# A change to a kernel

A Trainium2 kernel in raw Bass. Each change is traced through the code before it is run; then its result is given, and at the end why.

## The inputs

The reference program's inputs, by name, type and shape:

~~~text
x: float32 [16, 256, 256]
ctx_1024: float32 [16, 120, 256]
L0_attn_qkv_w: float32 [256, 768]
L0_attn_qkv_b: float32 [768]
L0_attn_gate_w: float32 [256, 256]
L0_attn_gate_b: float32 [256]
L0_attn_ln_g: float32 [256]
L0_attn_ln_b: float32 [256]
L0_xattn_Wq: float32 [256, 256]
L0_xattn_bq: float32 [256]
L0_xattn_Wk: float32 [256, 256]
L0_xattn_bk: float32 [256]
L0_xattn_Wv: float32 [256, 256]
L0_xattn_bv: float32 [256]
L0_xattn_Wo: float32 [256, 256]
L0_xattn_bo: float32 [256]
L0_ffn_gate_w: float32 [8, 256]
L0_ffn_w1: float32 [8, 256, 256]
L0_ffn_w2: float32 [8, 256, 256]
L0_ffn_w3: float32 [8, 256, 256]
L0_ffn_w1s: float32 [1, 256, 256]
L0_ffn_w2s: float32 [1, 256, 256]
L0_ffn_w3s: float32 [1, 256, 256]
~~~

## The kernel

This version passes the check below. Parts that the changes do not touch are left out, as marked.

~~~python
from contextlib import ExitStack
import concourse.bass as bass
from concourse import mybir
P = 128
ALU = mybir.AluOpType
ACT = mybir.ActivationFunctionType
AX = mybir.AxisListType
F32 = mybir.dt.float32
BF16 = mybir.dt.bfloat16
I32 = mybir.dt.int32
U32 = mybir.dt.uint32
LN_EPS = 1e-5
DEN_EPS = 1e-6
TOP_K = 2
# ... lines 15 to 38 left out
):
    B, T, D = x.shape
    S = ctx_mem.shape[1]
    E = w13.shape[0]
    HEADS = 16
    HD = D // HEADS
    KC = D // P
    TT = T // P
    NT = B * TT
    HC = P // HD
    QH = HC // 2
    UNITS = TT * KC * 2
# ... lines 51 to 60 stand in the diff
        def sem(name):
            return ctx.enter_context(nc.semaphore(name))
        banks = [ctx.enter_context(nc.psum_tensor(f"bank{i}", [P, 512], F32)) for i in range(8)]
        A, BB, C, DD, EE, FF, GG, HH = banks
        def half(bank):
            return bank[:].rearrange("p (a n) -> p a n", a=2)
# ... lines 67 to 70 left out
        wv_sb = sb("wv_sb", [P, KC, D])
# ... lines 72 to 77 stand in the diff
        bv_row = sb("bv_row", [P, D])
# ... lines 79 to 82 left out
        before = sb("before", [P, P], BF16)
        ones_b = sb("ones_b", [P, P], BF16)
        head_mask = sb("head_mask", [P, HC])
# ... lines 86 to 96 stand in the diff
        rstd1 = sb("rstd1", [P, TT])
        z1 = sb("z1", [P, TT, D])
        xn_t = sb("xn_t", [P, KC, T])
        th = sb("th", [P, KC, T])
        gate = sb("gate", [P, KC, T])
        kg = sb("kg", [P, KC, T])
        kg1 = sb("kg1", [P, KC, T])
        ek = sb("ek", [P, KC, T])
        eq = sb("eq", [P, KC, T])
        q1 = sb("q1", [P, KC, T])
        q_t, k_t = q1, kg1
# ... lines 108 to 114 left out
        k_blk = sb("k_blk", [P, KC, HC, S])
# ... lines 116 to 120 left out
        z2 = sb("z2", [P, TT, D])
        z2_t = sb("z2_t", [P, KC, T])
        q2_t = sb("q2_t", [P, KC, T])
        mx = sb("mx", [P, 2, QH])
# ... lines 125 to 132 stand in the diff
        var3 = sb("var3", [P, TT])
        rstd3 = sb("rstd3", [P, TT])
        z3 = sb("z3", [P, TT, D])
# ... lines 136 to 144 left out
        score = sb("score", [P, TT, TOP_K])
        pick = sb("pick", [P, TT, TOP_K, E])
        pick_b = sb("pick_b", [P, TT, E], BF16)
# ... lines 148 to 155 stand in the diff
        cnt = sb("cnt", [P, E])
        tiles_i = sb("tiles_i", [P, E], I32)
        tiles = sb("tiles", [P, E])
        tile_end = sb("tile_end", [P, E])
        coef = sb("coef", [P, E])
        iota_t = sb("iota_t", [1, EXPERT_TILES])
        tile_e = sb("tile_e", [1, EXPERT_TILES])
# ... lines 163 to 185 stand in the diff
            sem(n) for n in ("stats1_s", "mv1_s", "var1_s", "rstd1_s", "z1_s", "z1t_p", "xnt_s"))
        gate_p, k_p, q_p, v_p, sc_p, av_p = (sem(n) for n in ("gate_p", "k_p", "q_p", "v_p", "sc_p", "av_p"))
        th_s, gate_s, kg_s, kg1_s, ek_s, q1_s, qt_s, kt_s, v_s, at_s, den_s, rden_s, x2_s = (
            sem(n) for n in ("th_s", "gate_s", "kg_s", "kg1_s", "ek_s", "q1_s", "qt_s", "kt_s", "v_s", "at_s", "den_s",
                             "rden_s", "x2_s"))
        ctxt_p, k2_p, v2_p, z2t_p, q2_p, s_p, pt_p, o_p, den2_p, y_p = (
            sem(n) for n in ("ctxt_p", "k2_p", "v2_p", "z2t_p", "q2_p", "s_p", "pt_p", "o_p", "den2_p", "y_p"))
# ... lines 193 to 195 left out
        max_s, sub_s, exp_s, pt_s, rec_s, ot_s, xb_s, x3_s = (
            sem(n) for n in ("max_s", "sub_s", "exp_s", "pt_s", "rec_s", "ot_s", "xb_s", "x3_s"))
        stats3_s, mv3_s, var3_s, rstd3_s, z3_s, z3t_p, x3t_s, lgt_p, lgt_s, lg_p, lg_s = (
            sem(n) for n in ("stats3_s", "mv3_s", "var3_s", "rstd3_s", "z3_s", "z3t_p", "x3t_s", "lgt_p", "lgt_s",
                             "lg_p", "lg_s"))
        top_s, topi_s, topf_s, diff_s, ediff_s, esum_s, erec_s, score_s, pick_s, pickb_s, rank_p = (
            sem(n) for n in ("top_s", "topi_s", "topf_s", "diff_s", "ediff_s", "esum_s", "erec_s", "score_s", "pick_s",
                             "pickb_s", "rank_p"))
        posx_s, base_s, posm_s, posf_s, pos_s, xs_s, scattered = (
# ... lines 205 to 221 stand in the diff
        vectors = (ln_g, ln_b, b_qkv[0:D], b_qkv[D:2 * D], b_gate, bq, bk)
# ... lines 223 to 226 left out
        def after(eng, s, count):
            if not isinstance(count, int) or count > 0:
                eng.wait_ge(s, count)
        def apart(eng):
            eng.nop(nofuse=True)
        @block.sync
        def _(sp):
            sp.dma_start(x_all[:, 0:TT, :], x_v[0]).then_inc(x_in, 16)
# ... lines 235 to 267 stand in the diff
                with nc.allow_non_contiguous_dma(reason="channels onto partitions, once"):
                    act.dma_start(cols[:, i, :], v.rearrange("(c p) -> p c", p=P)).then_inc(cols_in, 16)
# ... lines 270 to 275 stand in the diff
                act.wait_ge(z1t_p, b + 1)
# ... lines 277 to 316 left out
            def q2_scale(b):
                act.wait_ge(q2_p, b + 1)
                after(act, s_p, UNITS * b)
                for c in range(KC):
                    i = act.activation(q2_t[:, c, :], half(DD)[:, c, :], ACT.Identity, bias=cols2[:, 2, c:c + 1],
                                       scale=SCALE)
# ... lines 323 to 326 left out
            def p_copy(b, u):
                j, h0 = (u // 2) % 2, (u // 4) * HC + (u % 2) * QH
                act.wait_ge(pt_p, UNITS * b + u + 1)
                if u == 0:
                    after(act, o_p, b)
                bank = (GG, HH)[u % 2]
                act.copy(p_t[:, h0:h0 + QH, j * P:(j + 1) * P],
# ... lines 334 to 352 stand in the diff
                for u in range(UNITS + 1):
                    if has2 and u < UNITS:
                        soft_exp(j, u)
                    if has1 and u == 0:
                        gate_tanh(i)
                    if has1 and u == 1:
                        k2_bias(i)
                    if has1 and u == 3:
                        q_exp(i)
                    if has3 and u == 5:
                        x3_copy(l)
                    if has2 and 1 <= u < UNITS:
                        p_copy(j, u - 1)
                    if has1 and u == 1:
                        k_exp(i)
                    if more1 and u == 6:
                        norm_t(i + 1)
                if has1:
                    z2_copy(i)
                if has3:
# ... lines 373 to 393 stand in the diff
                after(act, eu_s, n - 1)
                act.activation(eth[:, s, :], (C, DD)[s][:, 0:D], ACT.Tanh, scale=0.5).then_inc(eth_s, 1)
            def tile_copy_h(n, s):
                act.wait_ge(eht_p, n + 1)
# ... lines 398 to 408 stand in the diff
            tile_step(0, 0)
            tile_step(1, 1)
            with act.Fori(1, EXPERT_TILES // 2 - 1) as m:
                n = 2 * m
                tile_step(n, 0)
# ... lines 414 to 426 stand in the diff
            g.memset(ident[:], 1.0)
# ... lines 428 to 430 left out
            g.memset(head_mask[:], 1.0)
# ... lines 432 to 438 stand in the diff
            g.iota(iota_t[:], [[1, EXPERT_TILES]], base=0, channel_multiplier=0,
# ... lines 440 to 445 stand in the diff
                g.affine_select(out=causal3[:, d], in_=causal3[:, d], compare_op=ALU.is_ge, fill=0.0, base=0,
                                pattern=[[1, P]], channel_multiplier=-1)
# ... lines 448 to 451 left out
            g.affine_select(out=head_mask[:], in_=head_mask[:], compare_op=ALU.is_ge, fill=0.0, base=0,
                            pattern=[[-HD, HC]], channel_multiplier=1).then_inc(zeroed, 1)
            pool.wait_ge(zeroed, 2)
# ... lines 455 to 461 stand in the diff
            g.tensor_scalar(cols2[:, 1, :], cols[:, BG, :], 0.5, None, ALU.mult).then_inc(cols_ready, 1)
            g.tensor_scalar(cols2[:, 2, :], cols[:, BQ2, :], SCALE, None, ALU.mult).then_inc(cols_ready, 1)
            def rstd(b, mv, mv_s, var, var_s, out_, out_s, twice, readers):
                pool.wait_ge(mv_s, b + 1)
                apart(pool)
                scale, offset = (1.0 + LN_EPS, LN_EPS * LN_EPS) if twice else (1.0, LN_EPS)
# ... lines 468 to 471 left out
            def k_blocks(b, c):
                pool.wait_ge(k2_s, b + 1)
                after(pool, s_p, UNITS * b - UNITS // KC * (KC - 1 - c))
                g.tensor_tensor(k_blk[:, c], k2[:, c:c + 1, :].to_broadcast([P, HC, S]),
                                head_mask[:].rearrange("p (h a) -> p h a", a=1).to_broadcast([P, HC, S]),
                                ALU.mult).then_inc(kblk_s, 1)
            def residual_bias(b):
                pool.wait_ge(x2_s, b + 1)
                pool.wait_ge(z2_s, b + 1)
                x2 = x_all[:, bass.ds(b * TT, TT), :]
# ... lines 482 to 488 stand in the diff
                for j in range(TT):
                    for k in range(TOP_K):
# ... lines 491 to 497 stand in the diff
                if has2:
                    residual_bias(j)
                if has3:
                    rstd(l, mv3, mv3_s, var3, var3_s, rstd3, rstd3_s, False, z3_s)
                if has1:
                    k_blocks(i, 0)
# ... lines 504 to 554 stand in the diff
                for m in range(KC):
# ... lines 556 to 559 left out
            def project_rows(bank, src, w, c0):
                for j in range(TT):
                    for c in range(KC):
                        i = pe.matmul(half(bank)[:, j, :], src[:, c, j * P:(j + 1) * P], w[:, c, c0:c0 + D],
                                      start=(c == 0), stop=(c == KC - 1))
                return i
# ... lines 566 to 600 left out
            def values(b):
# ... lines 602 to 607 stand in the diff
                pe.matmul(A[:, 0:D + 1], at[:, 2, :], v_ext[:, 1, :], start=False, stop=True).then_inc(av_p, 1)
# ... lines 609 to 627 left out
            def q2_proj(b):
                pe.wait_ge(z2t_s, b + 1)
                pe.wait_ge(x2_s, b + 1)
                project(DD, wq_sb, 0, z2_t).then_inc(q2_p, 1)
            def head_scores(b, u):
                c, j, h0 = u // 4, (u // 2) % 2, (u % 2) * QH
                if u == 0:
                    pe.wait_ge(q2t_s, b + 1)
# ... lines 636 to 641 stand in the diff
                pe.wait_ge(exp_s, UNITS * b + u + 1)
                after(pe, pt_s, UNITS * b + u - 1)
                bank = (GG, HH)[u % 2]
# ... lines 645 to 647 left out
            def head_values(b):
                pe.wait_ge(vpad_s, b + 1)
# ... lines 650 to 655 stand in the diff
                    for c in range(KC):
# ... lines 657 to 663 left out
            def out_proj(b):
                pe.wait_ge(ot_s, b + 1)
                project_rows(C, o_t, wo_sb, 0).then_inc(y_p, 1)
            def z3_turn(b):
                pe.wait_ge(z3_s, b + 1)
                turn_tiles(C, z3).then_inc(z3t_p, 1)
# ... lines 670 to 676 stand in the diff
                pe.wait_ge(lgt_s, b + 1)
                apart(pe)
# ... lines 679 to 681 left out
            def ranks(b):
                pe.wait_ge(pickb_s, b + 1)
                pe.wait_ge(lg_s, b + 1)
                pe.matmul(C[:, 0:E], before[:], pick_b[:, 0, :], start=True, stop=True)
                pe.matmul(C[:, E:2 * E], before[:], pick_b[:, 1, :], start=True, stop=False)
# ... lines 687 to 693 stand in the diff
                if has1:
# ... lines 695 to 697 left out
                for u in range(UNITS + 1):
# ... lines 699 to 712 left out
                    if has3 and u == 2:
# ... lines 714 to 719 stand in the diff
                        values(i)
                    if has3 and u == 6:
# ... lines 722 to 726 left out
                if has1:
# ... lines 728 to 752 stand in the diff
                for c in range(KC):
                    i = pe.transpose((A, BB)[s][:, c * P:(c + 1) * P], xe[:, s, c * P:(c + 1) * P], ident[:])
                i.then_inc(xet_p, 1)
            def tile_up(n, s):
                e = nc.tensor.value_load(tab_e[0:1, bass.ds(n, 1)], min_val=0, max_val=E - 1)
                pe.wait_ge(xet_s, n + 1)
                after(pe, eh_s, n - 1)
                for c in range(KC):
                    i = pe.matmul((C, DD)[s][:], xe_t[:, s, c, :], w13_sb[:, bass.ds(e, 1), c, :].squeeze(1),
                                  start=(c == 0), stop=(c == KC - 1))
                i.then_inc(h_p, 1)
            def tile_turn_h(n, s):
# ... lines 765 to 768 left out
                i.then_inc(eht_p, 1)
            def tile_down(n, s):
                e = nc.tensor.value_load(tab_e[0:1, bass.ds(n, 1)], min_val=0, max_val=E - 1)
                pe.wait_ge(eht_s, n + 1)
                after(pe, ey_s, n - 1)
                for c in range(KC):
# ... lines 775 to 791 stand in the diff
                tile_step(n, 0)
# ... lines 793 to 817 stand in the diff
                after(dve, readers, b)
                apart(dve)
# ... lines 820 to 891 left out
            def v_place(b):
                dve.wait_ge(v2_p, b + 1)
                after(dve, o_p, b)
                src = BB[0:S, 0:D].rearrange("s (g e d) -> s g e d", e=2, d=HD)
# ... lines 896 to 900 left out
            def soft_shift(b, u):
                bank = (EE, FF)[u % 2][:, 0:QH * S].rearrange("p (h s) -> p h s", h=QH)
# ... lines 903 to 970 left out
            def place(b):
                dve.wait_ge(rank_p, b + 1)
                dve.tensor_tensor(posx[:], C[:, 0:TT * E].rearrange("p (j e) -> p j e", j=TT),
                                  base[:].rearrange("p (a e) -> p a e", a=1).to_broadcast([P, TT, E]),
                                  ALU.add).then_inc(posx_s, 1)
                dve.wait_ge(posx_s, b + 1)
                dve.tensor_tensor(base[:], C[:, 2 * E:3 * E], base[:], ALU.add).then_inc(base_s, 1)
                for k in range(TOP_K):
# ... lines 979 to 991 stand in the diff
                if has2:
                    v_place(j)
                for u in range(UNITS):
                    if has2:
                        soft_shift(j, u)
                    if more1 and u == 0:
                        moments1(i + 1)
                    if has1 and u == 1:
                        k_gated(i)
                        k_plus(i)
                    if has3 and u == 2:
                        residual2(l)
                        moments3(l)
                    if u == 3:
                        if more1:
                            norm1(i + 1)
                        if has1:
                            q_elu(i)
                            k_elu(i)
                        if has3:
                            norm3(l)
                        if has1:
# ... lines 1014 to 1019 stand in the diff
                    if has3 and u == 6:
                        logits_copy(l)
                    if has1 and u == 6:
                        norm2(i)
# ... lines 1024 to 1043 stand in the diff
            dve.wait_ge(tab_step, 1)
            dve.tensor_scalar(tiles_i[:], cnt[:], 1.0 / P, 0.5 - 0.5 / P, ALU.mult, ALU.add).then_inc(tab_step, 1)
# ... lines 1046 to 1062 left out
            dve.tensor_reduce(tile_e[:], past, AX.X, ALU.add).then_inc(tab_step, 1)
            dve.wait_ge(tab_step, t0 + 3)
            dve.tensor_reduce(tile_r[:], past_c, AX.X, ALU.add).then_inc(tab_step, 1)
            dve.tensor_scalar(tab_e[:], tile_e[:], float(E - 1), None, ALU.min).then_inc(tab_step, 1)
            dve.wait_ge(tab_step, t0 + 5)
            dve.scalar_tensor_tensor(out=tile_r[:], in0=iota_t[:], scalar=float(P), in1=tile_r[:], op0=ALU.mult,
# ... lines 1069 to 1089 stand in the diff
                dve.scalar_tensor_tensor(out=eu[:, s, :], in0=eth[:, s, :], scalar=1.0, in1=bank[:, 0:D], op0=ALU.add,
                                         op1=ALU.mult).then_inc(eu_s, 1)
                dve.wait_ge(eu_s, n + 1)
                after(dve, eht_p, n - 1)
                dve.scalar_tensor_tensor(out=eh[:, s, :], in0=eu[:, s, :], scalar=0.5, in1=bank[:, D:2 * D],
# ... lines 1095 to 1132 stand in the diff
    from concourse import mybir as _mybir
# ... lines 1134 to 1163 left out
~~~

## The check

Each version is built for the chip and then run in the instruction-level simulator with its race detector on. The run must end, and the outputs must be finite and agree with the reference within bounds. A version can fail by a data race, a semaphore race, a deadlock, NaN or inf, wrong values, a read of memory that it has not written, or a refusal by the build. The simulator fills memory that was never written with NaN and refuses most reads of bytes that still belong to an earlier tile. The race detector takes semaphore waits and drains, with what follows from them, as order. Queue order serves between TensorE's matmuls and transposes, except in the row-tile case below; on another engine it does not order a compute instruction's write after an earlier compute instruction's read, whatever the distance. It also counts as data races, when nothing orders them, two engines on one PSUM bank and 32-partition quadrant, reads included; two matmuls from different row tiles of one tiling mode into one bank and quadrant; and two Pool instructions in which different Q7 cores both read or both write the same 16 partitions, the cores being counted from each operand's start partition. A wait on an engine's compute instruction covers its earlier compute instructions. Most reads of SBUF or PSUM bytes last written under another tensor's name are refused, padding included.

## Change 1, to the kernel above

~~~diff
--- before.py
+++ after.py
@@ -51,10 +51,12 @@
     SCALE = float(HD) ** -0.5
     REGION = B * T + P
     IDLE_ROW = E * REGION
+    ROW = D + 1
+    SPARE_ROW = B * T * TOP_K
     EXPERT_TILES = TOP_K * NT + E
     PR = 4
-    rows_in = nc.dram_tensor("rows_in", (IDLE_ROW + P, D), F32, kind="Internal").ap()
-    rows_out = nc.dram_tensor("rows_out", (EXPERT_TILES * P, D), F32, kind="Internal").ap()
+    rows_in = nc.dram_tensor("rows_in", (IDLE_ROW + P, ROW), F32, kind="Internal").ap()
+    rows_out = nc.dram_tensor("rows_out", (SPARE_ROW + P, D), F32, kind="Internal").ap()
     with ExitStack() as ctx:
         def sb(name, shape, dt=F32):
             return ctx.enter_context(nc.sbuf_tensor(name, shape, dt))
@@ -72,6 +74,9 @@
         wo_sb = sb("wo_sb", [P, KC, D])
         router_sb = sb("router_sb", [P, KC, E])
         w13_sb = sb("w13_sb", [P, E, KC, 2 * D])
+        w2_sb = sb("w2_sb", [P, E, KC, D])
+        w13s_sb = sb("w13s_sb", [P, KC, 2 * D])
+        w2s_sb = sb("w2s_sb", [P, KC, D])
         cols = sb("cols", [P, 8, KC])
         G_, B_, BQ, BK, BG, BQ2, BK2 = range(7)
         cols2 = sb("cols2", [P, 4, KC])
@@ -86,11 +91,8 @@
         pair_ones = sb("pair_ones", [S, 2, 2 * HD])
         minus_half = sb("minus_half", [P, TT])
         iota_e = sb("iota_e", [P, E])
-        zeros = sb("zeros", [P, D])
+        pad_rows = sb("pad_rows", [P, ROW])
         x_all = sb("x_all", [P, NT, D])
-        x3n_t = sb("x3n_t", [P, KC, B * T])
-        pos_f = sb("pos_f", [P, NT, TOP_K])
-        pos_all = sb("pos_all", [P, NT, TOP_K], I32)
         stats1 = sb("stats1", [P, TT, 6])
         mv1 = sb("mv1", [P, TT, 2])
         var1 = sb("var1", [P, TT])
@@ -125,8 +127,6 @@
         pr = sb("pr", [P, PR, QH, S])
         p_full = sb("p_full", [P, HEADS, T])
         p_t = p_full[0:S]
-        assert E * KC * D <= HEADS * T
-        w2_sb = p_full[:].rearrange("p h t -> p (h t)")[:, 0:E * KC * D].rearrange("p (e c n) -> p e c n", e=E, c=KC)
         o_t = sb("o_t", [P, KC, T])
         stats3 = sb("stats3", [P, TT, 6])
         mv3 = sb("mv3", [P, TT, 2])
@@ -148,8 +148,13 @@
         base = sb("base", [P, E])
         posx = sb("posx", [P, TT, E])
         posm = sb("posm", [P, TT, TOP_K, E])
+        pos_f = sb("pos_f", [P, TT, TOP_K])
         pos_cur = sb("pos_cur", [P, TT, TOP_K], I32)
-        xs = sb("xs", [P, TT, TOP_K, D])
+        xs = sb("xs", [P, TT, TOP_K, ROW])
+        dest = sb("dest", [P, TT, TOP_K])
+        x3n_t = sb("x3n_t", [P, KC, T])
+        sth = sb("sth", [P, KC, T])
+        sh = sb("sh", [P, KC, T])
         iota_p = sb("iota_p", [P, 1])
         ebase = sb("ebase", [P, E])
         pad_i = sb("pad_i", [P, E], I32)
@@ -163,23 +168,20 @@
         tile_r = sb("tile_r", [1, EXPERT_TILES])
         tab_e = sb("tab_e", [1, EXPERT_TILES], I32)
         tab_r = sb("tab_r", [1, EXPERT_TILES], I32)
-        assert EXPERT_TILES * E <= 2 * KC * T and KC * 3 * D <= KC * HC * S
+        assert 2 * EXPERT_TILES * E <= PR * QH * S
         pr_flat = pr[:].rearrange("p a h s -> p (a h s)")
         past, past_c = (pr_flat[0:1, k * EXPERT_TILES * E:(k + 1) * EXPERT_TILES * E]
                         .rearrange("p (n e) -> p n e", e=E) for k in range(2))
-        assert NT * TOP_K * (E - 1) <= KC * T and 2 * EXPERT_TILES * E + NT * TOP_K <= PR * QH * S
-        beyond, beyond_c = (t[:].rearrange("p c t -> p (c t)")[:, 0:NT * TOP_K * (E - 1)]
-                            .rearrange("p (n e) -> p n e", e=E - 1) for t in (ek, q1))
-        moved = pr_flat[:, 2 * EXPERT_TILES * E:2 * EXPERT_TILES * E + NT * TOP_K]
-        k_blk_flat = k_blk[:].rearrange("p c h s -> p (c h s)")
-        w13s_sb = k_blk_flat[:, 0:KC * 2 * D].rearrange("p (c n) -> p c n", c=KC)
-        w2s_sb = k_blk_flat[:, KC * 2 * D:KC * 3 * D].rearrange("p (c n) -> p c n", c=KC)
-        xe, xe_t, eth, eu, eh, eh_t, ey = (t[:] for t in (z1, xn_t, th, gate, kg, kg1, ek))
+        xe = sb("xe", [P, 2, ROW])
+        dest_all = sb("dest_all", [P, EXPERT_TILES])
+        dest_i = sb("dest_i", [P, 2], I32)
+        xe_t, eth, eu, eh, eh_t, ey = (t[:] for t in (xn_t, th, gate, kg, kg1, ek))
         xe_t = xe_t.rearrange("p s (c t) -> p s c t", c=KC)
         eh_t = eh_t.rearrange("p s (c t) -> p s c t", c=KC)
-        sth, su, sh, sum1, sum2, fin = (t[:] for t in (eq, q1, q_t, k_t, z2, z3))
-        got = xs[:].rearrange("p j k d -> p (j k) d")
-        pos_now = sb("pos_now", [P, TT, TOP_K], I32)
+        GOT = 4
+        assert B % GOT == 0 and GOT * TT * TOP_K * D <= HEADS * T
+        got = p_full[:].rearrange("p h t -> p (h t)")[:, 0:GOT * TT * TOP_K * D].rearrange(
+            "p (g j k d) -> p g j k d", g=GOT, j=TT, k=TOP_K)
         x_in, ctx_in, w_in, cols_in, exp_w_in = (sem(n) for n in ("x_in", "ctx_in", "w_in", "cols_in", "exp_w_in"))
         cols_ready, const, zeroed = sem("cols_ready"), sem("const"), sem("zeroed")
         stats1_s, mv1_s, var1_s, rstd1_s, z1_s, z1t_p, xnt_s = (
@@ -205,17 +207,20 @@
             sem(n) for n in ("posx_s", "base_s", "posm_s", "posf_s", "pos_s", "xs_s", "scattered"))
         base0_s, vones_s, padi_s, padded, idle_in, tab_step, tab_s = (
             sem(n) for n in ("base0_s", "vones_s", "padi_s", "padded", "idle_in", "tab_step", "tab_s"))
-        moved_s = sem("moved_s")
         shared_in, w2_in = sem("shared_in"), sem("w2_in")
         xe_in = [sem("xe_in0"), sem("xe_in1")]
-        xet_p, xet_s, h_p, eth_s, eu_s, eh_s, eht_p, eht_s, ey_p, ey_s, ey_out = (
+        ey_out = [sem("ey_out0"), sem("ey_out1")]
+        xet_p, xet_s, h_p, eth_s, eu_s, eh_s, eht_p, eht_s, ey_p, ey_s, dest_s = (
             sem(n) for n in ("xet_p", "xet_s", "h_p", "eth_s", "eu_s", "eh_s", "eht_p", "eht_s", "ey_p", "ey_s",
-                             "ey_out"))
-        a_p, b_p, sth_s, su_s, sh_s, sy_p, posn_s, got_s, sum1_s, sum2_s, fin_s, fin_out = (
-            sem(n) for n in ("a_p", "b_p", "sth_s", "su_s", "sh_s", "sy_p", "posn_s", "got_s", "sum1_s", "sum2_s",
-                             "fin_s", "fin_out"))
+                             "dest_s"))
+        a_p, b_p, sth_s, su_s, sh_s, sy_p, x4_s = (
+            sem(n) for n in ("a_p", "b_p", "sth_s", "su_s", "sh_s", "sy_p", "x4_s"))
+        xdest_s, dstep_s, sum1_s, fin_s, fin_out, dest0_s = (
+            sem(n) for n in ("xdest_s", "dstep_s", "sum1_s", "fin_s", "fin_out", "dest0_s"))
+        got_in = [sem(f"got_in{k}") for k in range(GOT)]
         x_v = x.rearrange("b (j p) d -> b p j d", p=P)
         out_v = out.rearrange("b (j p) d -> b p j d", p=P)
+        got_v = rows_out[0:SPARE_ROW, :].rearrange("(b j p k) d -> b p j k d", j=TT, p=P, k=TOP_K)
         weights = ((wg_sb, w_gate), (wqkv_sb, w_qkv), (wk_sb, wk_t), (wv_sb, wv_t), (wq_sb, wq_t), (wo_sb, wo_t),
                    (router_sb, router_t))
         shared_weights = ((w13s_sb, w13s), (w2s_sb, w2s))
@@ -235,33 +240,36 @@
             sp.dma_start(ctx_sb[:], ctx_mem[0]).then_inc(ctx_in, 16)
             for dst, src in weights:
                 sp.dma_start(dst[:], src.rearrange("(c p) n -> p c n", p=P)).then_inc(w_in, 16)
+            for dst, src in shared_weights:
+                sp.dma_start(dst[:], src.rearrange("(c p) n -> p c n", p=P)).then_inc(shared_in, 16)
             with sp.Fori(1, B) as b:
                 sp.wait_ge(x_in, 16 * b)
                 sp.dma_start(x_all[:, bass.ds(b * TT, TT), :], x_v[bass.ds(b, 1)].squeeze(0)).then_inc(x_in, 16)
                 sp.wait_ge(ctxt_p, b)
                 sp.dma_start(ctx_sb[:], ctx_mem[bass.ds(b, 1)].squeeze(0)).then_inc(ctx_in, 16)
-            sp.wait_ge(o_p, B)
-            sp.dma_start(w2_sb, w2.rearrange("e (c p) n -> p e c n", p=P)).then_inc(w2_in, 16)
-            sp.wait_ge(s_p, UNITS * B)
-            for dst, src in shared_weights:
-                sp.dma_start(dst, src.rearrange("(c p) n -> p c n", p=P)).then_inc(shared_in, 16)
             sp.wait_ge(scattered, 16 * B * TT * TOP_K)
             sp.wait_ge(padded, 16 * E)
             sp.wait_ge(idle_in, 16)
             sp.wait_ge(tab_s, 1)
             def load_tile(n, s):
                 row = nc.sync.value_load(tab_r[0:1, bass.ds(n, 1)], min_val=0, max_val=IDLE_ROW)
-                after(sp, xet_p, n - 1)
+                after(sp, xet_s, n - 1)
                 sp.dma_start(xe[:, s, :], rows_in[bass.ds(row, P), :]).then_inc(xe_in[s], 16)
             load_tile(0, 0)
             load_tile(1, 1)
             with sp.Fori(1, EXPERT_TILES // 2) as m:
                 load_tile(2 * m, 0)
                 load_tile(2 * m + 1, 1)
-            with sp.Fori(0, B) as b:
-                sp.wait_ge(fin_s, b + 1)
-                sp.dma_start(out_v[bass.ds(b, 1)].squeeze(0), fin).then_inc(fin_out, 16)
-            sp.wait_ge(fin_out, 16 * B)
+            sp.wait_ge(ey_out[0], 8 * EXPERT_TILES)
+            sp.wait_ge(ey_out[1], 8 * EXPERT_TILES)
+            def load_got(b, k):
+                after(sp, fin_s, b - GOT + 1)
+                sp.dma_start(got[:, k], got_v[bass.ds(b, 1)].squeeze(0)).then_inc(got_in[k], 16)
+            for b in range(GOT):
+                load_got(b, b)
+            with sp.Fori(1, B // GOT) as m:
+                for k in range(GOT):
+                    load_got(GOT * m + k, k)
         @block.scalar
         def _(act):
             for i, v in enumerate(vectors):
@@ -270,6 +278,7 @@
             for dst, v in rows:
                 act.dma_start(dst[:], v.rearrange("(a d) -> a d", a=1).to_broadcast([P, D])).then_inc(cols_in, 16)
             act.dma_start(w13_sb[:], w13.rearrange("e (c p) n -> p e c n", p=P)).then_inc(exp_w_in, 16)
+            act.dma_start(w2_sb[:], w2.rearrange("e (c p) n -> p e c n", p=P)).then_inc(exp_w_in, 16)
             act.wait_ge(cols_in, N_COLS)
             act.wait_ge(cols_ready, 4)
             def norm_t(b):
@@ -334,19 +343,24 @@
                          bank[0:S, :].rearrange("s (h t) -> s h t", h=QH)).then_inc(pt_s, 1)
             def x3_copy(b):
                 act.wait_ge(z3t_p, b + 1)
-                act.copy(x3n_t[:, :, bass.ds(b * T, T)], half(C)).then_inc(x3t_s, 1)
+                after(act, b_p, b)
+                act.copy(x3n_t[:], half(C)).then_inc(x3t_s, 1)
             def scale_rows(b):
                 act.wait_ge(score_s, b + 1)
                 after(act, scattered, 16 * TT * TOP_K * b)
                 for j in range(TT):
                     for k in range(TOP_K):
-                        i = act.activation(xs[:, j, k, :], z3[:, j, :], ACT.Copy, scale=score[:, j, k:k + 1])
+                        i = act.activation(xs[:, j, k, 0:D], z3[:, j, :], ACT.Copy, scale=score[:, j, k:k + 1])
                 i.then_inc(xs_s, 1)
+            def shared_tanh(b):
+                act.wait_ge(a_p, b + 1)
+                after(act, sh_s, b)
+                act.activation(sth[:], half(EE), ACT.Tanh, scale=0.5).then_inc(sth_s, 1)
             def router_exp(b):
                 act.wait_ge(diff_s, b + 1)
                 after(act, score_s, b)
                 act.activation(ediff[:], diff[:], ACT.Exp).then_inc(ediff_s, 1)
-            def turn(i, has1, has2, has3, more1):
+            def turn(i, has1, has2, has3, more1, has4=True):
                 j, l = i - 1, i - 2
                 if has1:
                     ctx_copy(i)
@@ -373,21 +387,25 @@
                     router_exp(l)
                 if has2:
                     p_copy(j, UNITS - 1)
+                if has3:
+                    shared_tanh(l)
                 if has1:
                     q2_scale(i)
                 if has3:
                     scale_rows(l)
             norm_t(0)
-            for i in range(3):
-                turn(i, True, i >= 1, i >= 2, True)
-            with act.Fori(3, B - 1) as i:
+            for i in range(4):
+                turn(i, True, i >= 1, i >= 2, True, i >= 3)
+            with act.Fori(4, B - 1) as i:
                 turn(i, True, True, True, True)
             turn(B - 1, True, True, True, False)
             turn(B, False, True, True, False)
             turn(B + 1, False, False, True, False)
+            turn(B + 2, False, False, False, False)
             def tile_copy_x(n, s):
                 act.wait_ge(xet_p, n + 1)
                 after(act, h_p, n - 1)
+                act.copy(dest_all[:, bass.ds(n, 1)], xe[:, s, D:D + 1])
                 act.copy(xe_t[:, s], (A, BB)[s][:, 0:D].rearrange("p (c t) -> p c t", c=KC)).then_inc(xet_s, 1)
             def tile_tanh(n, s):
                 act.wait_ge(h_p, n + 1)
@@ -398,11 +416,11 @@
                 after(act, ey_p, n - 1)
                 act.copy(eh_t[:, s], (EE, FF)[s][:, 0:D].rearrange("p (c t) -> p c t", c=KC)).then_inc(eht_s, 1)
             def tile_step(n, s, ahead2=True, ahead1=True):
+                if ahead1:
+                    tile_tanh(n + 1, 1 - s)
                 if ahead2:
                     tile_copy_x(n + 2, s)
                 tile_copy_h(n, s)
-                if ahead1:
-                    tile_tanh(n + 1, 1 - s)
             tile_copy_x(0, 0)
             tile_copy_x(1, 1)
             tile_tanh(0, 0)
@@ -414,13 +432,10 @@
                 tile_step(n + 1, 1)
             tile_step(EXPERT_TILES - 2, 0, ahead2=False)
             tile_step(EXPERT_TILES - 1, 1, ahead2=False, ahead1=False)
-            def shared_tanh(b):
-                act.wait_ge(a_p, b + 1)
-                after(act, su_s, b)
-                act.activation(sth, half(A), ACT.Tanh, scale=0.5).then_inc(sth_s, 1)
-            shared_tanh(0)
-            with act.Fori(1, B) as b:
-                shared_tanh(b)
+            with act.Fori(0, B) as b:
+                act.wait_ge(fin_s, b + 1)
+                act.dma_start(out_v[bass.ds(b, 1)].squeeze(0), x_all[:, bass.ds(b * TT, TT), :]).then_inc(fin_out, 16)
+            act.wait_ge(fin_out, 16 * B)
         @block.gpsimd
         def _(pool):
             g = nc.gpsimd
@@ -432,7 +447,9 @@
             g.memset(pair_ones[:], 0.0)
             g.memset(minus_half[:], -0.5)
             g.memset(v_pad[:], 0.0)
-            g.memset(zeros[:], 0.0)
+            g.memset(pad_rows[:], 0.0)
+            g.iota(dest[:], [[P * TOP_K, TT], [1, TOP_K]], base=0, channel_multiplier=TOP_K,
+                   allow_small_or_imprecise_dtypes=True)
             g.iota(iota_e[:], [[1, E]], base=0, channel_multiplier=0, allow_small_or_imprecise_dtypes=True)
             g.iota(ebase[:], [[REGION, E]], base=0, channel_multiplier=0, allow_small_or_imprecise_dtypes=True)
             g.iota(iota_p[:], [[0, 1]], base=0, channel_multiplier=1, allow_small_or_imprecise_dtypes=True)
@@ -440,6 +457,8 @@
                    allow_small_or_imprecise_dtypes=True)
             g.memset(v_ext[:, :, D:D + 1], 1.0).then_inc(zeroed, 1)
             pool.wait_ge(zeroed, 1)
+            g.iota(pad_rows[:, D:ROW], [[0, 1]], base=SPARE_ROW, channel_multiplier=1,
+                   allow_small_or_imprecise_dtypes=True)
             g.affine_select(out=ident[:], in_=ident[:], compare_op=ALU.is_equal, fill=0.0, base=0,
                             pattern=[[-1, P]], channel_multiplier=1)
             for d in (0, 2):
@@ -455,7 +474,7 @@
             g.affine_select(out=head_mask[:], in_=head_mask[:], compare_op=ALU.is_ge, fill=0.0, base=HD - 1,
                             pattern=[[HD, HC]], channel_multiplier=-1).then_inc(const, 1)
             pool.wait_ge(const, 1)
-            g.dma_start(rows_in[IDLE_ROW:IDLE_ROW + P, :], zeros[:]).then_inc(idle_in, 16)
+            g.dma_start(rows_in[IDLE_ROW:IDLE_ROW + P, :], pad_rows[:]).then_inc(idle_in, 16)
             pool.wait_ge(cols_in, N_COLS)
             g.memset(cols2[:, 3, :], 0.5).then_inc(cols_ready, 1)
             g.tensor_scalar(cols2[:, 0, :], cols[:, BQ, :], 1.0, None, ALU.add).then_inc(cols_ready, 1)
@@ -482,7 +501,16 @@
                 g.tensor_tensor(x2, x2,
                                 bo_row[:].rearrange("p (a d) -> p a d", a=1).to_broadcast([P, TT, D]),
                                 ALU.add).then_inc(xb_s, 1)
+            def mark_rows(b):
+                after(pool, scattered, 16 * TT * TOP_K * b)
+                after(pool, dstep_s, b)
+                apart(pool)
+                g.tensor_copy(xs[:, :, :, D:ROW].squeeze(3), dest[:]).then_inc(xdest_s, 1)
+                pool.wait_ge(xdest_s, b + 1)
+                apart(pool)
+                g.tensor_scalar(dest[:], dest[:], float(T * TOP_K), None, ALU.add).then_inc(dstep_s, 1)
             def scatter(b):
+                pool.wait_ge(xdest_s, b + 1)
                 pool.wait_ge(xs_s, b + 1)
                 pool.wait_ge(pos_s, b + 1)
                 apart(pool)
@@ -491,7 +519,7 @@
                         g.indirect_dma_start(
                             out=rows_in[:], out_offset=bass.IndirectOffsetOnAxis(ap=pos_cur[:, j, k:k + 1], axis=0),
                             in_=xs[:, j, k, :], in_offset=None).then_inc(scattered, 16)
-            def turn(i, has1, has2, has3, more1):
+            def turn(i, has1, has2, has3, more1, has4=True):
                 j, l = i - 1, i - 2
                 if more1:
                     rstd(i + 1, mv1, mv1_s, var1, var1_s, rstd1, rstd1_s, True, z1_s)
@@ -504,51 +532,38 @@
                     rstd(i, mv2, mv2_s, var2, var2_s, rstd2, rstd2_s, False, z2_s)
                     k_blocks(i, 1)
                 if has3:
+                    mark_rows(l)
                     scatter(l)
             rstd(0, mv1, mv1_s, var1, var1_s, rstd1, rstd1_s, True, z1_s)
-            for i in range(3):
-                turn(i, True, i >= 1, i >= 2, True)
-            with pool.Fori(3, B - 1) as i:
+            for i in range(4):
+                turn(i, True, i >= 1, i >= 2, True, i >= 3)
+            with pool.Fori(4, B - 1) as i:
                 turn(i, True, True, True, True)
             turn(B - 1, True, True, True, False)
             turn(B, False, True, True, False)
             turn(B + 1, False, False, True, False)
+            turn(B + 2, False, False, False, False)
             pool.wait_ge(padi_s, 1)
             for e in range(E):
                 g.indirect_dma_start(out=rows_in[:], out_offset=bass.IndirectOffsetOnAxis(ap=pad_i[:, e:e + 1], axis=0),
-                                     in_=zeros[:], in_offset=None).then_inc(padded, 16)
+                                     in_=pad_rows[:], in_offset=None).then_inc(padded, 16)
             def store_tile(n, s):
+                pool.wait_ge(xet_s, n + 1)
+                after(pool, ey_out[s], (n - s) * 8)
+                apart(pool)
+                g.tensor_copy(dest_i[:, s:s + 1], dest_all[:, bass.ds(n, 1)]).then_inc(dest_s, 1)
+                pool.wait_ge(dest_s, n + 1)
                 pool.wait_ge(ey_s, n + 1)
-                after(pool, ey_out, 16 * n)
-                g.dma_start(rows_out[bass.ds(n * P, P), :], ey[:, s, :]).then_inc(ey_out, 16)
+                apart(pool)
+                g.indirect_dma_start(out=rows_out[:],
+                                     out_offset=bass.IndirectOffsetOnAxis(ap=dest_i[:, s:s + 1], axis=0),
+                                     in_=ey[:, s, :], in_offset=None,
+                                     bounds_check=SPARE_ROW - 1, oob_is_err=False).then_inc(ey_out[s], 16)
             store_tile(0, 0)
             store_tile(1, 1)
             with pool.Fori(1, EXPERT_TILES // 2) as m:
                 store_tile(2 * m, 0)
                 store_tile(2 * m + 1, 1)
-            pool.wait_ge(ey_out, 16 * EXPERT_TILES)
-            pool.wait_ge(moved_s, 4)
-            def gather(b):
-                after(pool, got_s, 16 * TT * TOP_K * b)
-                g.tensor_copy(pos_now[:], pos_all[:, bass.ds(b * TT, TT), :]).then_inc(posn_s, 1)
-                pool.wait_ge(posn_s, b + 1)
-                after(pool, sum1_s, b)
-                apart(pool)
-                for j in range(TT):
-                    for k in range(TOP_K):
-                        g.indirect_dma_start(
-                            out=got[:, j * TOP_K + k, :], out_offset=None, in_=rows_out[:],
-                            in_offset=bass.IndirectOffsetOnAxis(ap=pos_now[:, j, k:k + 1], axis=0),
-                        ).then_inc(got_s, 16)
-                pool.wait_ge(got_s, 16 * TT * TOP_K * (b + 1))
-                g_v = got.rearrange("p (j k) d -> p j k d", k=TOP_K)
-                g.tensor_tensor(sum1, g_v[:, :, 0, :], g_v[:, :, 1, :], ALU.add).then_inc(sum1_s, 1)
-                pool.wait_ge(sum1_s, b + 1)
-                after(pool, fin_s, b)
-                g.tensor_tensor(sum2, sum1, x_all[:, bass.ds(b * TT, TT), :], ALU.add).then_inc(sum2_s, 1)
-            gather(0)
-            with pool.Fori(1, B) as b:
-                gather(b)
         @block.tensor
         def _(pe):
             def project(bank, w, c0, src, n=T):
@@ -602,6 +617,7 @@
                 pe.wait_ge(at_s, b + 1)
                 pe.wait_ge(v_s, b + 1)
                 pe.wait_ge(kg_s, b + 1)
+                after(pe, x4_s, b - 2)
                 pe.wait_ge(q1_s, b + 1)
                 pe.matmul(DD[:, 0:D + 1], at[:, 0, :], v_ext[:, 0, :], start=True, stop=True)
                 pe.matmul(A[:, 0:D + 1], at[:, 1, :], v_ext[:, 0, :], start=True, stop=False)
@@ -636,6 +652,8 @@
                 if u % 4 == 0:
                     pe.wait_ge(kblk_s, KC * b + c + 1)
                 after(pe, sub_s, UNITS * b + u - 1)
+                if u < 2:
+                    after(pe, (su_s, sh_s)[u], b - 1)
                 pe.matmul((EE, FF)[u % 2][:, 0:QH * S], q2_t[:, c, j * P:(j + 1) * P],
                           k_blk[:, c, h0:h0 + QH, :], start=True, stop=True).then_inc(s_p, 1)
             def p_turn(b, u):
@@ -650,6 +668,8 @@
                 pe.wait_ge(pt_s, UNITS * (b + 1))
                 if not isinstance(b, int) or b + 2 <= B:
                     pe.wait_ge(q2t_s, b + 2 if not isinstance(b, int) else min(b + 2, B))
+                if isinstance(b, int):
+                    after(pe, x4_s, b - 1)
                 for bank, w, done in ((DD, pair_ones, den2_p), (C, None, o_p)):
                     if w is None:
                         after(pe, base_s, b)
@@ -670,7 +690,7 @@
             def logits_t(b):
                 pe.wait_ge(x3t_s, b + 1)
                 for c in range(KC):
-                    i = pe.matmul(C[0:E, 0:T], router_sb[:, c, :], x3n_t[:, c, bass.ds(b * T, T)],
+                    i = pe.matmul(C[0:E, 0:T], router_sb[:, c, :], x3n_t[:, c, :],
                                   start=(c == 0), stop=(c == KC - 1))
                 i.then_inc(lgt_p, 1)
             def logits(b):
@@ -687,7 +707,21 @@
                 pe.matmul(C[:, E:2 * E], ones_b[:], pick_b[:, 0, :], start=False, stop=True)
                 pe.matmul(C[:, 2 * E:3 * E], ones_b[:], pick_b[:, 0, :], start=True, stop=False)
                 pe.matmul(C[:, 2 * E:3 * E], ones_b[:], pick_b[:, 1, :], start=False, stop=True).then_inc(rank_p, 1)
-            def turn(i, has1, has2, has3, more1):
+            def shared_up(b, bank, w0, done):
+                pe.wait_ge(x3t_s, b + 1)
+                pe.wait_ge(sub_s, UNITS * (b + 2) if not isinstance(b, int) else UNITS * min(b + 2, B))
+                for m in range(KC):
+                    for c in range(KC):
+                        i = pe.matmul(half(bank)[:, m, :], w13s_sb[:, c, w0 + m * P:w0 + (m + 1) * P],
+                                      x3n_t[:, c, :], start=(c == 0), stop=(c == KC - 1))
+                i.then_inc(done, 1)
+            def shared_down(b):
+                pe.wait_ge(sh_s, b + 1)
+                pe.wait_ge(kg_s, b + 4 if not isinstance(b, int) else min(b + 4, B))
+                if isinstance(b, int):
+                    pe.wait_ge(rec_s, min(b + 2, B))
+                project_rows(DD, sh, w2s_sb, 0).then_inc(sy_p, 1)
+            def turn(i, has1, has2, has3, more1, has4=True):
                 j, l = i - 1, i - 2
                 if has2:
                     v2_proj(j)
@@ -714,6 +748,8 @@
                         out_proj(l)
                     if has1 and u == 3:
                         v_proj(i)
+                    if has4 and u == 4:
+                        shared_down(i - 3)
                     if has1 and u == 4:
                         scores(i)
                     if has1 and u == 5:
@@ -728,25 +764,28 @@
                     z2_turn(i)
                 if has2:
                     p_turn(j, UNITS - 1)
+                if has3:
+                    shared_up(l, EE, 0, a_p)
                 if has1:
                     q2_proj(i)
                 if has3:
+                    shared_up(l, FF, D, b_p)
                     ranks(l)
             pe.wait_ge(const, 1)
             pe.wait_ge(w_in, 16 * len(weights))
             z1_turn(0)
-            for i in range(3):
-                turn(i, True, i >= 1, i >= 2, True)
-            with pe.Fori(3, B - 1) as i:
+            for i in range(4):
+                turn(i, True, i >= 1, i >= 2, True, i >= 3)
+            with pe.Fori(4, B - 1) as i:
                 turn(i, True, True, True, True)
             turn(B - 1, True, True, True, False)
             turn(B, False, True, True, False)
             turn(B + 1, False, False, True, False)
-            pe.wait_ge(exp_w_in, 16)
-            pe.wait_ge(w2_in, 16)
+            turn(B + 2, False, False, False, False)
+            pe.wait_ge(exp_w_in, 32)
             pe.wait_ge(tab_s, 1)
             pe.wait_ge(base_s, B)
-            pe.wait_ge(x3_s, B)
+            pe.wait_ge(x4_s, B)
             def tile_turn_x(n, s):
                 pe.wait_ge(xe_in[s], (n - s) * 8 + 16)
                 after(pe, xet_s, n - 1)
@@ -775,17 +814,18 @@
                     i = pe.matmul((GG, HH)[s][:, 0:D], eh_t[:, s, c, :], w2_sb[:, bass.ds(e, 1), c, :].squeeze(1),
                                   start=(c == 0), stop=(c == KC - 1))
                 i.then_inc(ey_p, 1)
-            def tile_step(n, s, ahead2=True, ahead1=True):
+            def tile_step(n, s, ahead2=True, ahead1=True, behind=True):
+                if ahead1:
+                    tile_up(n + 1, 1 - s)
                 if ahead2:
                     tile_turn_x(n + 2, s)
+                if behind:
+                    tile_down(n - 1, 1 - s)
                 tile_turn_h(n, s)
-                if ahead1:
-                    tile_up(n + 1, 1 - s)
-                tile_down(n, s)
             tile_turn_x(0, 0)
             tile_turn_x(1, 1)
             tile_up(0, 0)
-            tile_step(0, 0)
+            tile_step(0, 0, behind=False)
             tile_step(1, 1)
             with pe.Fori(1, EXPERT_TILES // 2 - 1) as m:
                 n = 2 * m
@@ -793,25 +833,7 @@
                 tile_step(n + 1, 1)
             tile_step(EXPERT_TILES - 2, 0, ahead2=False)
             tile_step(EXPERT_TILES - 1, 1, ahead2=False, ahead1=False)
-            pe.wait_ge(shared_in, 32)
-            pe.wait_ge(xet_s, EXPERT_TILES)
-            def shared_up(b):
-                after(pe, sh_s, b)
-                for bank, w0, done in ((A, 0, a_p), (BB, D, b_p)):
-                    for m in range(KC):
-                        for c in range(KC):
-                            i = pe.matmul(half(bank)[:, m, :], w13s_sb[:, c, w0 + m * P:w0 + (m + 1) * P],
-                                          x3n_t[:, c, bass.ds(b * T, T)], start=(c == 0), stop=(c == KC - 1))
-                    i.then_inc(done, 1)
-            def shared_down(b):
-                pe.wait_ge(sh_s, b + 1)
-                after(pe, fin_s, b)
-                project_rows(C, sh, w2s_sb, 0).then_inc(sy_p, 1)
-            shared_up(0)
-            shared_down(0)
-            with pe.Fori(1, B) as b:
-                shared_up(b)
-                shared_down(b)
+            tile_down(EXPERT_TILES - 1, 1)
         @block.vector
         def _(dve):
             def moments(b, stats, stats_s, mv, mv_s, readers):
@@ -979,13 +1001,26 @@
                     i = dve.tensor_tensor(posm[:, :, k, :], pick[:, :, k, :], posx[:], ALU.mult)
                 i.then_inc(posm_s, 1)
                 dve.wait_ge(posm_s, b + 1)
-                pos_b = pos_f[:, bass.ds(b * TT, TT), :]
-                dve.tensor_reduce(pos_b, posm[:], AX.X, ALU.add).then_inc(posf_s, 1)
+                dve.tensor_reduce(pos_f[:], posm[:], AX.X, ALU.add).then_inc(posf_s, 1)
                 dve.wait_ge(posf_s, b + 1)
                 after(dve, scattered, 16 * TT * TOP_K * b)
                 apart(dve)
-                dve.tensor_copy(pos_cur[:], pos_b).then_inc(pos_s, 1)
-            def turn(i, has1, has2, has3, more1):
+                dve.tensor_copy(pos_cur[:], pos_f[:]).then_inc(pos_s, 1)
+            def shared_gate(b):
+                dve.wait_ge(sth_s, b + 1)
+                dve.scalar_tensor_tensor(out=sth[:], in0=sth[:], scalar=1.0, in1=half(EE), op0=ALU.add,
+                                         op1=ALU.mult).then_inc(su_s, 1)
+            def shared_mult(b):
+                dve.wait_ge(su_s, b + 1)
+                dve.wait_ge(b_p, b + 1)
+                after(dve, sy_p, b)
+                dve.scalar_tensor_tensor(out=sh[:], in0=sth[:], scalar=0.5, in1=half(FF), op0=ALU.mult,
+                                         op1=ALU.mult).then_inc(sh_s, 1)
+            def residual3(b):
+                dve.wait_ge(sy_p, b + 1)
+                x3 = x_all[:, bass.ds(b * TT, TT), :]
+                dve.tensor_tensor(x3, half(DD), x3, ALU.add).then_inc(x4_s, 1)
+            def turn(i, has1, has2, has3, more1, has4=True):
                 j, l = i - 1, i - 2
                 if has3:
                     soft_divide(l)
@@ -1014,6 +1049,8 @@
                             v_bias(i)
                     if has1 and u == 4:
                         mask(i)
+                    if has4 and u == 4:
+                        residual3(i - 3)
                     if has1 and u == 5:
                         residual1(i)
                         moments2(i)
@@ -1024,20 +1061,23 @@
                 if has3:
                     choose(l)
                     score_rows(l)
+                    shared_gate(l)
                     place(l)
+                    shared_mult(l)
             dve.wait_ge(const, 1)
             dve.wait_ge(cols_in, N_COLS)
             dve.tensor_copy(base[:], ebase[:]).then_inc(base0_s, 1)
             dve.wait_ge(base0_s, 1)
             moments1(0)
             norm1(0)
-            for i in range(3):
-                turn(i, True, i >= 1, i >= 2, True)
-            with dve.Fori(3, B - 1) as i:
+            for i in range(4):
+                turn(i, True, i >= 1, i >= 2, True, i >= 3)
+            with dve.Fori(4, B - 1) as i:
                 turn(i, True, True, True, True)
             turn(B - 1, True, True, True, False)
             turn(B, False, True, True, False)
             turn(B + 1, False, False, True, False)
+            turn(B + 2, False, False, False, False)
             dve.wait_ge(base_s, B)
             dve.tensor_scalar(pad_i[:], base[:], iota_p[:, 0:1], None, ALU.add).then_inc(padi_s, 1)
             dve.tensor_tensor(cnt[:], base[:], ebase[:], ALU.subtract).then_inc(tab_step, 1)
@@ -1069,21 +1109,6 @@
                                      op1=ALU.add).then_inc(tab_step, 1)
             dve.wait_ge(tab_step, t0 + 6)
             dve.tensor_scalar(tab_r[:], tile_r[:], float(IDLE_ROW), None, ALU.min).then_inc(tab_s, 1)
-            n_pos = NT * TOP_K
-            pos_flat = pos_f[:].rearrange("p n k -> p (n k)")
-            pos_wide = pos_flat.rearrange("p (n a) -> p n a", a=1).to_broadcast([P, n_pos, E - 1])
-            dve.tensor_tensor(beyond, pos_wide,
-                              ebase[:, 1:E].rearrange("p (a e) -> p a e", a=1).to_broadcast([P, n_pos, E - 1]),
-                              ALU.is_ge).then_inc(moved_s, 1)
-            dve.wait_ge(moved_s, 1)
-            dve.tensor_tensor(beyond_c, beyond,
-                              coef[:, 0:E - 1].rearrange("p (a e) -> p a e", a=1).to_broadcast([P, n_pos, E - 1]),
-                              ALU.mult).then_inc(moved_s, 1)
-            dve.wait_ge(moved_s, 2)
-            dve.tensor_reduce(moved, beyond_c, AX.X, ALU.add).then_inc(moved_s, 1)
-            dve.wait_ge(moved_s, 3)
-            dve.tensor_tensor(pos_all[:].rearrange("p n k -> p (n k)"), pos_flat, moved,
-                              ALU.subtract).then_inc(moved_s, 1)
             def tile_silu(n, s):
                 bank = (C, DD)[s]
                 dve.wait_ge(eth_s, n + 1)
@@ -1095,38 +1120,37 @@
                                          op0=ALU.mult, op1=ALU.mult).then_inc(eh_s, 1)
             def tile_copy_y(n, s):
                 dve.wait_ge(ey_p, n + 1)
-                after(dve, ey_out, 16 * (n - 1))
+                after(dve, ey_out[s], (n - s) * 8)
                 dve.tensor_copy(ey[:, s, :], (GG, HH)[s][:, 0:D]).then_inc(ey_s, 1)
             dve.wait_ge(kt_s, B)
             dve.wait_ge(h_p, 1)
             tile_silu(0, 0)
+            tile_silu(1, 1)
             def tile_pair(n):
+                tile_copy_y(n - 1, 1)
                 tile_silu(n + 1, 1)
                 tile_copy_y(n, 0)
                 tile_silu(n + 2, 0)
-                tile_copy_y(n + 1, 1)
-            tile_pair(0)
+            tile_copy_y(0, 0)
+            tile_silu(2, 0)
             with dve.Fori(1, EXPERT_TILES // 2 - 1) as m:
                 tile_pair(2 * m)
+            tile_copy_y(EXPERT_TILES - 3, 1)
             tile_silu(EXPERT_TILES - 1, 1)
             tile_copy_y(EXPERT_TILES - 2, 0)
             tile_copy_y(EXPERT_TILES - 1, 1)
-            def shared_expert(b):
-                dve.wait_ge(sth_s, b + 1)
-                dve.scalar_tensor_tensor(out=su, in0=sth, scalar=1.0, in1=half(A), op0=ALU.add,
-                                         op1=ALU.mult).then_inc(su_s, 1)
-                dve.wait_ge(su_s, b + 1)
-                dve.wait_ge(b_p, b + 1)
-                after(dve, sy_p, b)
-                dve.scalar_tensor_tensor(out=sh, in0=su, scalar=0.5, in1=half(BB), op0=ALU.mult,
-                                         op1=ALU.mult).then_inc(sh_s, 1)
-                dve.wait_ge(sy_p, b + 1)
-                dve.wait_ge(sum2_s, b + 1)
-                after(dve, fin_out, 16 * b)
-                dve.tensor_tensor(fin, half(C), sum2, ALU.add).then_inc(fin_s, 1)
-            shared_expert(0)
-            with dve.Fori(1, B) as b:
-                shared_expert(b)
+            def add_got(b, k):
+                dve.wait_ge(got_in[k], (b - k) * (16 // GOT) + 16)
+                x4 = x_all[:, bass.ds(b * TT, TT), :]
+                apart(dve)
+                dve.tensor_tensor(x4, got[:, k, :, 0, :], x4, ALU.add).then_inc(sum1_s, 1)
+                dve.wait_ge(sum1_s, b + 1)
+                dve.tensor_tensor(x4, got[:, k, :, 1, :], x4, ALU.add).then_inc(fin_s, 1)
+            for b in range(GOT):
+                add_got(b, b)
+            with dve.Fori(1, B // GOT) as m:
+                for k in range(GOT):
+                    add_got(GOT * m + k, k)
 def kernel(**inputs):
     import numpy as _np
     import concourse.bacc as _bacc
~~~

### Trace

**1. Hunks, in order.**
- Row layout: ROW = D+1 and SPARE_ROW. rows_in gets the extra column; rows_out is indexed by output row.
- SBUF: w2_sb, w13s_sb, w2s_sb, xe, dest, dest_all, dest_i, sth and sh become own tensors. x3n_t and pos_f shrink to one batch. pad_rows replaces zeros. got aliases p_full.
- Semaphores: moved_s goes. x4_s, xdest_s, dstep_s, dest_s, ey_out[2] and got_in[4] arrive.
- sync: shared weights load at the start on shared_in. The w2 load leaves. load_got is added.
- scalar: w2 loads on exp_w_in; shared_tanh enters the turn; dest_all copy; tile order changes; output DMAs.
- gpsimd: pad_rows, dest, mark_rows; scatter by dest_i; gather removed.
- tensor: shared_up (EE, FF) and shared_down (DD) enter the turn; tile order changes; the late shared block is removed.
- vector: shared_gate, shared_mult, residual3 and add_got are added; the beyond/moved block is removed.

**2. Moved weights: w2.** `act.dma_start(w2_sb[:], ...).then_inc(exp_w_in, 16)` makes two increments of 16 on exp_w_in. PE waits `pe.wait_ge(exp_w_in, 32)` before the tiles. Only the full total passes that wait, so both loads have landed. The removed w2_in wait is replaced.

**3. Moved weights: w13s and w2s.** The writer is `sp.dma_start(dst[:], ...).then_inc(shared_in, 16)`, issued twice, total 32. The readers are `w13s_sb[:, c, w0 + m * P:...]` in shared_up and `project_rows(DD, sh, w2s_sb, 0)` in shared_down. Which line orders them?

The old code had `pe.wait_ge(shared_in, 32)` after the tiles; the diff removes it. The new shared_up is printed whole. It waits x3t_s and sub_s only. shared_down waits sh_s, kg_s and, for integers, rec_s. PE's opening is `pe.wait_ge(const, 1)`, `pe.wait_ge(w_in, 16 * len(weights))`, then z1_turn(0), with nothing added.

Could an unchanged, left-out line wait on shared_in? In the old code the shared loads were issued after `sp.wait_ge(s_p, UNITS * B)`. A wait for them inside an earlier PE turn would have blocked the s_p it depends on, and that version passed. So no such wait is there before turn 2.

**4. Indirect order for the same bytes.** w_in counts only the seven weight loads, issued before the shared ones. The later x_in and ctx_in loads come from the same queue. Could their completion imply that the shared loads landed? The Trainium skill's DMA page says that completion is not FIFO per issuing engine, that a later DMA's semaphore says nothing about an earlier one's other engines, and that a dependent access must wait on the first DMA's own semaphore. The check takes only waits and drains as order. SP never waits on shared_in either.

First trip: i = 2, l = 0, shared_up(0) reads w13s_sb. x3t_s >= 1 and sub_s >= 2*UNITS bring in the compute chain, none of it derived from shared_in. The DMA write and the PE read are therefore unordered: a data race on w13s_sb. The same holds for w2s_sb at turn i = 3, shared_down(0). In time the load has probably landed long before, so NaN is the less likely sign.

**5. Turn banks.** Does EE/FF conflict? shared_up(l) waits sub_s UNITS*(l+2). With i = 2, l = 0 that is all shifts of batch 1, issued within DVE's u loop of that turn. Next turn head_scores(b = 2, u = 0) waits su_s >= 1 and u = 1 waits sh_s >= 1, which shared_gate(0) and shared_mult(0) supply. The tanh read of EE precedes su_s through sth_s. Ordered.

DD: at i = 3, shared_down(0) waits kg_s 4 and sh_s 1. values(3) waits x4_s >= 1, given by residual3(0). The middle trip i = 10 gives x4_s >= 8, from residual3(7). In these turns it is closed by `after(pe, x4_s, b - 2)`.

**6. Turn deadlock.** DVE order at the turn end: choose, score_rows, shared_gate, place, shared_mult. PE order: shared_up EE, q2_proj, shared_up FF, ranks. ACT: router_exp, p_copy, shared_tanh, q2_scale, scale_rows. shared_gate needs sth_s, which needs a_p, issued before ranks. place needs ranks, and shared_mult needs b_p. No cycle appears. At the last turn i = B+2, shared_down(B-1) waits min(b+4, B) = B for kg_s and B for rec_s; both are reachable.

x3n_t is rewritten by x3_copy after b_p >= b; b_p follows both shared_up reads and the earlier logits reads.

**7. Pool marking.** mark_rows writes column D of xs while ACT writes 0:D, disjoint bytes. scatter waits xdest_s and xs_s. The next mark waits scattered 64*b (TT = TOP_K = 2) and dstep_s b. dest rows for b = 0 are p*2 + k + 256*j, matching the `(b j p k)` view. pad_rows' last column is SPARE_ROW + p, beyond bounds_check, so padding is dropped.

**8. Tile phase.** load_tile(2) waits xet_s 1, which follows the dest_all copy of xe slot 0 and the PE transpose. store_tile(2) waits ey_out[0] >= 16, met by store 0. tile_copy_y(2) waits the same value. PE runs up(1), turn_x(2), turn_h(0), up(2), turn_x(3), down(0), turn_h(1). DVE runs silu 0, silu 1, copy_y 0, silu 2, then copy_y 1. silu(1) needs up(1), silu(2) needs turn_h(0): both come earlier on PE. The last step ends with tile_down(EXPERT_TILES - 1, 1) and the DVE tail's copy_y. No hang.

**9. Final add.** load_got(4, 0) waits fin_s >= 1. add_got(4, 0) waits got_in[0] >= 32 = (4)*4 + 16. SP waits both ey_out at 8*EXPERT_TILES, the full totals. The output DMA waits fin_s b+1, after both adds. That chain holds.

**10. Space and build.** The dead aliases beyond, moved and fin leave with their users. New tensors cannot be totalled against the left-out ones, so no space verdict is drawn. All new Pool instructions use SBUF only, and DVE's new ones take one PSUM input each.

**11. Weighing.** The certain fault is step 3: the PE reads of w13s_sb and w2s_sb have lost their wait on shared_in, on every schedule, first at shared_up(0) in turn 2. Nothing else traced fails before it. The forecast is a data race between the shared-weight DMA and the matmul.

Verdict before the run: it fails with a data race (chance of passing: 4 in 100).

### Result

The version passed the check.

## Why change 1 passed

A near version deadlocked:

~~~text
DeadlockException: Deadlock detected!
simulate(): machine quiescent with 13 timeline(s) still parked — deadlock:
  Core 0: DVE waits for PE, PE waits for DVE.
  The program has branches, so an instruction said to be still to come may never run.
  Core 0: DVE is stuck at I-3183 (TensorReduce, kernel.py:923): s_p (Sem139) is 8 and must be >= 9. PE I-1552 (Matmult, kernel.py:656) would add 1, but PE is stuck at it; 39 more instructions would add to it.
[cut]
~~~

From that version to this one:

~~~diff
--- before.py
+++ after.py
@@ -558,5 +558,6 @@
                 g.indirect_dma_start(out=rows_out[:],
                                      out_offset=bass.IndirectOffsetOnAxis(ap=dest_i[:, s:s + 1], axis=0),
-                                     in_=ey[:, s, :], in_offset=None).then_inc(ey_out[s], 16)
+                                     in_=ey[:, s, :], in_offset=None,
+                                     bounds_check=SPARE_ROW - 1, oob_is_err=False).then_inc(ey_out[s], 16)
             store_tile(0, 0)
             store_tile(1, 1)
@@ -653,5 +654,5 @@
                 after(pe, sub_s, UNITS * b + u - 1)
                 if u < 2:
-                    after(pe, (su_s, sh_s)[u], b)
+                    after(pe, (su_s, sh_s)[u], b - 1)
                 pe.matmul((EE, FF)[u % 2][:, 0:QH * S], q2_t[:, c, j * P:(j + 1) * P],
                           k_blk[:, c, h0:h0 + QH, :], start=True, stop=True).then_inc(s_p, 1)
@@ -668,4 +669,6 @@
                 if not isinstance(b, int) or b + 2 <= B:
                     pe.wait_ge(q2t_s, b + 2 if not isinstance(b, int) else min(b + 2, B))
+                if isinstance(b, int):
+                    after(pe, x4_s, b - 1)
                 for bank, w, done in ((DD, pair_ones, den2_p), (C, None, o_p)):
                     if w is None:
~~~

The easiest break is EE and FF, now shared by attention scores and the shared expert. `shared_up(l, EE, 0, a_p)` runs at the end of PE's turn, after that turn's head_scores, and DVE's `shared_gate(l)` runs at the end of its turn, after every soft_shift. With j = i-1 and l = i-2, head_scores(b) in turn b+1 may, of shared_gate's work, only demand what the previous turn finished: shared_gate(b-2), so su_s of b-1. `after(pe, (su_s, sh_s)[u], b - 1)` asks exactly that. It also suffices: head_scores(2, 0) waits for su_s 1, the read of EE from shared_up(0).

The near version asked for b. The message's s_p value of 8 is one batch's UNITS, so the missing ninth increment is likely head_scores(1, 0) in turn 2. That matmul waited for su_s 1, which shared_gate(0) gives only after the soft_shift loop, where DVE sat waiting for s_p 9. The cycle follows from the code and the message.

For the shared weights, the likely reason for the pass is that turn 2 comes after a waited load that stands behind them on the same queue: by the Trainium skill's DMA page each SDMA engine's semaphore increment lands only after every earlier write from that engine. The first Fori's x_in and ctx_in loads follow both weight DMAs on SP, and turn 2 depends on such data.

The trace in hindsight. Step 4 went wrong. Step 3 found correctly that no printed line waits on shared_in; step 4 then made that a certain checker race. Step 4 wrote "takes only waits and drains as order" and left out the rest of the stated rule, "with what follows from them". The position of `then_inc(shared_in, 16)` before the Fori with `then_inc(x_in, 16)` suggested the cover. That this is what satisfied the detector is likely, not shown by any message.

The Trainium skill's DMA page limits such cover: completion is not FIFO per issuing engine, and a later k = 1 DMA's semaphore says nothing about an earlier k = 16 DMA's other engines. So on a chip, by that page, the cover needs a later load on every SDMA engine that the weight loads used, as the x_in load with its 128 partitions is; not run. The passing version has no wait on shared_in.

Step 11's "on every schedule" fell with this. Steps 5 and 6 closed the real cycle soundly: su_s 1 for b = 2 and shared_gate after the shifts are right. Step 10 was wrong in a detail without effect on the verdict: not every new DVE instruction takes a PSUM input, since the two adds of add_got read only got and x_all, both in SBUF.

To carry over. When a later pipeline stage borrows a bank from an earlier one, count whether the wait added to the earlier stage names work of the previous turn or of a later point in the same turn. When a DMA's own wait is removed, judge the checker's cover rule and the chip's completion rule separately.
